# Causal mask of the row-maximum scores rebuilt as one matmul per head with power-of-two bf16 tables, and a shorter source row for the minus-one key row

A Trainium2 kernel in raw Bass, reviewed for correctness before it was run.

## The reference

~~~python
import numpy as np
import jax
import jax.numpy as jnp
def _softmax(x, axis=-1):
    return jax.nn.softmax(x, axis=axis)
def _gelu(x):
    return jax.nn.gelu(x, approximate=True)
def _silu(x):
    return jax.nn.silu(x)
def _sigmoid(x):
    return jax.nn.sigmoid(x)
def _layernorm(x, axis=-1, eps=1e-05):
    m = jnp.mean(x, axis=axis, keepdims=True)
    v = jnp.var(x, axis=axis, keepdims=True)
    return (x - m) / jnp.sqrt(v + eps)
def _scatter_add(tgt, idx, src, axis=0):
    return tgt.at[idx].add(src)
def _segment_sum(src, seg, n):
    return jax.ops.segment_sum(src, seg, n)
kernel_name = 'mk_flamingo_gated_d1_seqx_r8_0f966a'
def setup_inputs(seed: int=0):
    np.random.seed(seed)
    _w = jnp.asarray
    def _rec_inputs():
        import jax
        import jax.numpy as jnp
        _rk = jax.random.key(seed)
        x = -0.0002928 + 1 * jax.random.normal(jax.random.fold_in(_rk, 1), (8, 256, 128), jnp.float32)
        _lenS = 256 - jax.random.randint(jax.random.fold_in(_rk, 7), (8,), 0, max(1, 256 // 4) + 1, jnp.int32)
        _lenS2 = 64 - jax.random.randint(jax.random.fold_in(_rk, 8), (8,), 0, max(1, 64 // 4) + 1, jnp.int32)
        _ctx_1024P = jax.random.normal(jax.random.fold_in(_rk, 11), (8, 16, 128), jnp.float32)
        _ctx_1024c = jax.random.dirichlet(jax.random.fold_in(_rk, 511), 0.3 * jnp.ones((16,), jnp.float32), (8, 64))
        _ctx_1024t = jnp.einsum('bsk,bkd->bsd', _ctx_1024c, _ctx_1024P)
        _ctx_1024t = _ctx_1024t * jax.lax.rsqrt(jnp.mean(jnp.square(_ctx_1024t)) + 1e-12) * 0.953939
        ctx_1024 = 0.000227908 + 0.99994 * (_ctx_1024t + 0.3 * jax.random.normal(jax.random.fold_in(_rk, 611), (8, 64, 128), jnp.float32))
        _g = jax.random.normal(jax.random.fold_in(_rk, 9001), (2, 1), jnp.float32)
        _g = jnp.sign(_g) * jnp.maximum(jnp.abs(_g), 1.0) + (_g == 0) * 1.0
        g_xattn = _g[0]
        g_ffn = _g[1]
        return (x, ctx_1024, g_xattn, g_ffn)
    x, ctx_1024, g_xattn, g_ffn = _rec_inputs()
    def _L0_xattn_setup():
        import jax, jax.numpy as jnp
        import numpy as np
        HEADS = 16
        key = jax.random.key(seed)
        ks = jax.random.split(key, 6)
        b, n, m, dim = (2, 256, 64, 128)
        s = dim ** (-0.5)
        return {'x': jax.random.normal(ks[0], (b, n, dim), jnp.float32), 'mem': jax.random.normal(ks[1], (b, m, dim), jnp.float32), 'Wq': jax.random.normal(ks[2], (dim, dim), jnp.float32) * s, 'Wkv': jax.random.normal(ks[3], (dim, 2 * dim), jnp.float32) * s, 'Wout': jax.random.normal(ks[4], (dim, dim), jnp.float32) * s, 'bout': jnp.zeros((dim,), jnp.float32)}
    _L0_xattn_all = _L0_xattn_setup()
    _L0_xattn_in = {k: v for k, v in _L0_xattn_all.items() if k in ('Wq', 'Wkv', 'Wout', 'bout')}
    del _L0_xattn_all
    def _L0_ffn_setup():
        import jax, jax.numpy as jnp
        import numpy as np
        D = 128
        H = 512
        E = 8
        TOPK = 2
        CAP_F = 1.25
        key = jax.random.key(seed)
        ks = jax.random.split(key, 6)
        sc = 0.02
        return {'x': jax.random.normal(ks[0], (4, 256, D), jnp.float32), 'Wg': jax.random.normal(ks[1], (D, E), jnp.float32) * sc, 'bg': jnp.zeros((E,), jnp.float32), 'W1': jax.random.normal(ks[2], (E, D, H), jnp.float32) * sc, 'W2': jax.random.normal(ks[3], (E, D, H), jnp.float32) * sc, 'W3': jax.random.normal(ks[4], (E, H, D), jnp.float32) * sc}
    _L0_ffn_all = _L0_ffn_setup()
    _L0_ffn_in = {k: v for k, v in _L0_ffn_all.items() if k in ('Wg', 'bg', 'W1', 'W2', 'W3')}
    del _L0_ffn_all
    return {'x': x, 'ctx_1024': ctx_1024, 'g_xattn': g_xattn, 'g_ffn': g_ffn, 'L0_xattn_Wq': _L0_xattn_in['Wq'], 'L0_xattn_Wkv': _L0_xattn_in['Wkv'], 'L0_xattn_Wout': _L0_xattn_in['Wout'], 'L0_xattn_bout': _L0_xattn_in['bout'], 'L0_ffn_Wg': _L0_ffn_in['Wg'], 'L0_ffn_bg': _L0_ffn_in['bg'], 'L0_ffn_W1': _L0_ffn_in['W1'], 'L0_ffn_W2': _L0_ffn_in['W2'], 'L0_ffn_W3': _L0_ffn_in['W3']}
def reference(x, ctx_1024, g_xattn, g_ffn, L0_xattn_Wq, L0_xattn_Wkv, L0_xattn_Wout, L0_xattn_bout, L0_ffn_Wg, L0_ffn_bg, L0_ffn_W1, L0_ffn_W2, L0_ffn_W3):
    import jax
    import jax.numpy as jnp
    def _L0_xattn_ref(x, mem, Wq, Wkv, Wout, bout):
        import jax, jax.numpy as jnp
        import numpy as np
        HEADS = 16
        b, n, dim = x.shape
        h = HEADS
        d = dim // h
        scale = d ** (-0.5)
        mem_len = mem.shape[1]
        q = x @ Wq
        xc = jnp.concatenate((mem, x), axis=1)
        kv = xc @ Wkv
        k, v = jnp.split(kv, 2, axis=-1)
        def to_heads(t):
            bb, nn, _ = t.shape
            return t.reshape(bb, nn, h, d).transpose(0, 2, 1, 3)
        q, k, v = (to_heads(q), to_heads(k), to_heads(v))
        dots = jnp.einsum('bhid,bhjd->bhij', q, k) * scale
        j = dots.shape[-1]
        i_idx = jnp.arange(n)[:, None]
        j_idx = jnp.arange(j)[None, :]
        mask = j_idx > i_idx + mem_len
        dots = jnp.where(mask[None, None], -jnp.inf, dots)
        attn = jax.nn.softmax(dots, axis=-1)
        out = jnp.einsum('bhij,bhjd->bhid', attn, v)
        out = out.transpose(0, 2, 1, 3).reshape(b, n, dim)
        return out @ Wout + bout
    def _L0_ffn_ref(x, Wg, bg, W1, W2, W3):
        import jax, jax.numpy as jnp
        import numpy as np
        D = 128
        H = 512
        E = 8
        TOPK = 2
        CAP_F = 1.25
        b, s, d = x.shape
        xt = x.reshape(-1, d)
        T = xt.shape[0]
        capacity = int(T / E * CAP_F)
        gate_logits = xt @ Wg + bg
        top_v, top_i = jax.lax.top_k(gate_logits, TOPK)
        expert_label = jax.nn.one_hot(top_i, E, dtype=xt.dtype).sum(axis=1)
        seq = jnp.cumsum(expert_label, axis=0) * expert_label
        valid = (seq > 0) & (seq <= capacity)
        slot = (seq - 1.0).astype(jnp.int32)
        flat_idx = jnp.where(valid, jnp.arange(E, dtype=jnp.int32)[None, :] * capacity + slot, E * capacity)
        src = jnp.broadcast_to(xt[:, None, :], (T, E, d)).reshape(-1, d)
        buf = jnp.zeros((E * capacity + 1, d), xt.dtype).at[flat_idx.reshape(-1)].set(src)
        disp = buf[:-1].reshape(E, capacity, d)
        h = jax.nn.silu(jnp.einsum('ecd,edh->ech', disp, W1)) * jnp.einsum('ecd,edh->ech', disp, W2)
        out = jnp.einsum('ech,ehd->ecd', h, W3)
        out_flat = jnp.concatenate([out.reshape(E * capacity, d), jnp.zeros((1, d), xt.dtype)], axis=0)
        all_expert_output = out_flat[flat_idx]
        sel = jnp.take_along_axis(all_expert_output, top_i[:, :, None], axis=1)
        routing_w = jax.nn.softmax(top_v, axis=-1)
        y = (routing_w[:, :, None] * sel).sum(axis=1)
        return y.reshape(b, s, d)
    x = x + jnp.tanh(g_xattn[0]) * _L0_xattn_ref(_layernorm(x, axis=-1), ctx_1024, L0_xattn_Wq, L0_xattn_Wkv, L0_xattn_Wout, L0_xattn_bout)
    x = x + jnp.tanh(g_ffn[0]) * _L0_ffn_ref(_layernorm(x, axis=-1), L0_ffn_Wg, L0_ffn_bg, L0_ffn_W1, L0_ffn_W2, L0_ffn_W3)
    return x
_drawn_inputs = setup_inputs
def setup_inputs(seed=0):
    import zlib
    import numpy as np
    out = dict(_drawn_inputs(seed))
    spreads = {'L0_xattn_bout': (0.0, 0.1), 'L0_ffn_bg': (0.0, 0.8)}
    factors = {'L0_ffn_Wg': 8.0, 'L0_ffn_W1': 8.0, 'L0_ffn_W2': 8.0, 'L0_ffn_W3': 8.0}
    for name, (base, spread) in spreads.items():
        noise = np.random.default_rng([zlib.crc32(name.encode()), seed]).standard_normal(out[name].shape)
        drawn = base * np.exp(spread * noise) if base else spread * noise
        out[name] = jnp.asarray(drawn.astype(out[name].dtype))
    for name, factor in factors.items():
        out[name] = (out[name] * factor).astype(out[name].dtype)
    return out
~~~

## The kernel before

This version passed the check below.

Parts that the change does not touch are left out, as marked.

~~~python
import concourse.bass as bass
from concourse import mybir
from contextlib import ExitStack
def flamingo_gated_block(nc, x, ctx, g_xattn, g_ffn, wq, wk, wv, wout, bout, wg, bg, w1, w2, w3,
                         slots_dram, answers_dram, out):
    fp32, bf16 = mybir.dt.float32, mybir.dt.bfloat16
    i32, u32 = mybir.dt.int32, mybir.dt.uint32
    ALU = mybir.AluOpType
    ACT = mybir.ActivationFunctionType
    AX = mybir.AxisListType
    B, N, D = x.shape
    M = ctx.shape[1]
    HEADS, HD = 16, 8
    PAIRS = HEADS // 2
    UP = 4
    UNITS = 2 * B
    KEYS = M + N
    T = B * N
    TILES = T // 128
    GROUPS = ((0, 1), (1, 1), (2, 2), (4, 2), (6, 2))
    GROUP_OF = [g for g, (_, n) in enumerate(GROUPS) for _ in range(n)]
    STORES = B // 2
    E, _, H = w1.shape
    HC = H // 128
    TOPK = 2
    CAP = int(T / E * 1.25)
    SLOTS = E * CAP
    ST_TILES = (CAP + 127) // 128
    LAST = CAP - 128 * (ST_TILES - 1)
    SCALE = float(HD) ** -0.5
    QROW = 6 * HD
    KROWS = QROW + 1
    QPART = (0, 0, 0, 1, 1, 2)
    KPART = (0, 1, 2, 0, 1, 0)
    VB = 18
    VBLKS = 3 * PAIRS * 2
    VW = 32
    ROW = D + 2
    NEVER = 1 << 22
    MASKED = -1e30
    CLEAR = 5
    EPS = 1e-5
    es = ExitStack()
    with es:
        def sb(name, shape, dt=fp32):
            return es.enter_context(nc.sbuf_tensor(name, shape, dt))
        def sem(name):
            return es.enter_context(nc.semaphore(name))
        PS = es.enter_context(nc.psum_tensor("PS", [128, 8, 512], fp32))
        xs = sb("xs", [128, TILES, D])
        kst = sb("kst", [128, B * PAIRS * KEYS], bf16)
        qst = sb("qst", [128, B * PAIRS * N], bf16)
        pt = sb("pt", [128, 2, 2 * UP, 512])
        vp = sb("vp", [128, B * VBLKS * VB + VW])
        kp = sb("kp", [128, 3, B, KEYS], bf16)
        qp = sb("qp", [128, 3, B, N], bf16)
        wqs = sb("wqs", [128, D])
        wks = sb("wks", [128, D])
        wvs = sb("wvs", [128, D])
        wos = sb("wos", [128, D])
        bb = sb("bb", [128, D])
        minus = sb("minus", [1, PAIRS * KEYS], bf16)
        wgs = sb("wgs", [128, E])
        bg2 = sb("bg2", [128, 2, E])
        gx = sb("gx", [128, 1])
        gf = sb("gf", [128, 1])
        tgx = sb("tgx", [128, 1])
        tgf = sb("tgf", [128, 1])
        ident = sb("ident", [128, 128])
        identb = sb("identb", [128, 128], bf16)
        halves = sb("halves", [128, 2, 128], bf16)
        maskb = sb("maskb", [128, 128], bf16)
        tri = sb("tri", [128, 128], bf16)
        ones = sb("ones", [128, 128], bf16)
        zeros = sb("zeros", [128, 256])
        half = sb("half", [128, 4])
        iotak = sb("iotak", [128, 4, E])
        blank = sb("blank", [128, CLEAR, ROW])
        stats = sb("stats", [128, 4, 6])
        mv = sb("mv", [128, TILES, 2])
        veps = sb("veps", [128, TILES])
        rstd = sb("rstd", [128, TILES])
        mv2 = sb("mv2", [128, 2, 2, 2])
        veps2 = sb("veps2", [128, 2, 2])
        rstd2 = sb("rstd2", [128, 2, 2])
        mxb = sb("mxb", [128, 2, 2, 2, UP], bf16)
        mrow = sb("mrow", [2 * UP, 2, N], bf16)
        work = sb("work", [128, 3 * (N + KEYS)])
        rec = sb("rec", [128, 2, UP, 2])
        rows = sb("rows", [128, B, TOPK, 2, ROW])
        lg = sb("lg", [128, 2, E])
        top = sb("top", [128, 2, 8])
        topi = sb("topi", [128, 2, 8], u32)
        idxf = sb("idxf", [128, 4])
        oh = sb("oh", [128, 4, E])
# ... lines 96 to 107 left out
        ptf = pt[:, 1, :, :].rearrange("p b c -> p (b c)")
        hcat = ptf[:, 0:B * KEYS].rearrange("p (b k) -> p b k", k=KEYS)
        o = B * KEYS
        xn = [ptf[:, o + 2 * D * i:o + 2 * D * i + 2 * D].rearrange("p (t d) -> p t d", d=D) for i in range(2)]
        o += 4 * D
        ctxs = ptf[:, o:o + 4 * D].rearrange("p (t d) -> p t d", d=D)
        rq = [work[:, N * i:N * i + N] for i in range(3)]
        rk = [work[:, 3 * N + KEYS * i:3 * N + KEYS * i + KEYS] for i in range(3)]
        att = work[:, 0:4 * D].rearrange("p (a t d) -> p a t d", a=2, t=2)
        ots = work[:, 2 * N:4 * N].rearrange("p (a n) -> p a n", a=2)
        attT = work[:, 4 * N:5 * N]
        h2t = work[:, 5 * N:6 * N]
        def keys_of(r, g):
            b0, n = GROUPS[g]
            return kst[r, b0 * PAIRS * KEYS:(b0 + n) * PAIRS * KEYS].rearrange("p (g b k) -> p g b k", g=PAIRS, b=n)
        def queries_of(r, g):
            b0, n = GROUPS[g]
            return qst[r, b0 * PAIRS * N:(b0 + n) * PAIRS * N].rearrange("p (g b n) -> p g b n", g=PAIRS, b=n)
        kf = kst[:, :].bitcast(fp32)
        o = 0
# ... lines 128 to 141 left out
        def vblock(b, chunk, pair, par):
            v0 = ((b * 3 + chunk) * 2 * PAIRS + 2 * pair + par) * VB
            return vp[:, v0:v0 + VW]
        def vplaces(p0, p1, b, chunk, n):
            v = vp[p0:p1, (b * 3 + chunk) * 2 * PAIRS * VB:(b * 3 + chunk + n) * 2 * PAIRS * VB]
            return bass.AP(tensor=v.tensor, offset=v.offset,
                           ap=[v.ap[0], [2 * VB, n * PAIRS], [VB + HD + 1, 2], [1, HD]])
        def vones(p0, p1, b, chunk, par, n):
            v = vp[p0:p1, (b * 3 + chunk) * 2 * PAIRS * VB + par * VB + 9 * par + HD:
                   (b * 3 + chunk) * 2 * PAIRS * VB + par * VB + 9 * par + HD + 1]
            return bass.AP(tensor=v.tensor, offset=v.offset,
                           ap=[v.ap[0], [3 * 2 * PAIRS * VB, B - b], [2 * VB, n * PAIRS]])
        w_in = sem("w_in")
        x_in = [sem(f"x_in{g}") for g in range(len(GROUPS))]
# ... lines 156 to 159 left out
        vp_set = sem("vp_set")
        fixed_in = [sem(f"fixed_in{g}") for g in range(len(GROUPS))]
        consts = sem("consts")
        cast = sem("cast")
        bias_scaled = sem("bias_scaled")
# ... lines 165 to 215 left out
        pos_ready = sem("pos_ready")
        wts_done = sem("wts_done")
        dest_ready = sem("dest_ready")
        halfway = sem("halfway")
        sent = [sem(f"sent{i}") for i in range(2)]
        wx_in = [sem(f"wx_in{i}") for i in range(2)]
        w3_in = [sem(f"w3_in{i}") for i in range(2)]
        ex_in = [sem(f"ex_in{e}") for e in range(E)]
        xT_ready = sem("xT_ready")
        xT_done = sem("xT_done")
        h_ready = sem("h_ready")
        gate_done = sem("gate_done")
        hid_done = sem("hid_done")
        yT_ready = sem("yT_ready")
        yT_done = sem("yT_done")
        yo_ready = sem("yo_ready")
        last_ready = sem("last_ready")
        yr_done = sem("yr_done")
        added = sem("added")
        stored = sem("stored")
        S_ROUTE = 7
        S_WTS = 5
        S_STAT = 2 * TILES
        N_CONSTS = 16
        EVERY, BATCHES = range(UNITS), range(B)
        SL = 16
        AT_S1 = -2 * SL
        AT_MAX = -2 * SL + 2
        AT_MT = -SL + 4
        AT_MROW = -SL + 5
        AT_S2 = 0
        AT_EXP = 1
        AT_SEL = (9, 17)
        AT_PV = tuple(SL + 5 + 2 * i for i in range(5))
        AT_OTS = SL + 15
        AT_OT = 2 * SL + 1
        AT_INV = 2 * SL + 3
        AT_NORM = 2 * SL + 4
        AT_ATTT = 2 * SL + 6
        AT_ATTC = 2 * SL + 8
        AT_PROJ = 2 * SL + 10
        AT_X1 = 2 * SL + 12
        AT_STAT = (2 * SL + 13, 2 * SL + 15)
        AT_RSTD = 2 * SL + 15
        AT_TOK = 3 * SL + 2
        AT_H2T = 3 * SL + 6
        AT_H2C = 3 * SL + 8
        AT_LG = 3 * SL + 10
        AT_TOP = (3 * SL + 12, 3 * SL + 13, 3 * SL + 15, 4 * SL, 4 * SL + 1, 4 * SL + 3, 4 * SL + 5, 4 * SL + 6)
        AT_E01 = 4 * SL + 4
        AT_POS = 4 * SL + 13
        AT_DEST = (4 * SL + 8, 4 * SL + 15, 5 * SL, 5 * SL + 1, 5 * SL + 2)
        AT_SENT = (5 * SL + 4, 5 * SL + 6, 5 * SL + 12, 5 * SL + 20)
        LATE = B - 2
        LATE_TOP = tuple(3 * SL + 12 + i // 2 for i in range(8))
        LATE_E01 = 3 * SL + 14
        LATE_POS = 3 * SL + 15
        LATE_DEST = (3 * SL + 15, 4 * SL, 4 * SL + 1, 4 * SL + 1, 4 * SL + 2)
        LATE_SENT = ((4 * SL + 3, 4 * SL + 4, 4 * SL + 20, 4 * SL + 21), (4 * SL + 3, 4 * SL + 4, 4 * SL + 5, 4 * SL + 6))
# ... lines 275 to 277 left out
        def batch_due(tick, slot, at, late_at=None):
            U = due(tick, slot, at)
            if U in EVERY and U % 2 and (late_at is None or U // 2 < LATE):
                return U // 2
            if late_at is not None:
                U = due(tick, slot, late_at)
# ... lines 284 to 286 left out
        O = PS[:, 6, 0:N]
        MT = PS[0:2 * UP, 6, N:2 * N]
        OT = PS[:, 7, 0:N].rearrange("p (t j c) -> p t j c", t=2, j=UP)
        MISC = PS[:, 7, N:2 * N]
        LOGITS = PS[:, 7, 0:2 * E].rearrange("p (t e) -> p t e", e=E)
        POS = PS[:, 7, 2 * E:4 * E].rearrange("p (t e) -> p t e", e=E)
        POS_LATE = PS[:, 0, 0:2 * E].rearrange("p (t e) -> p t e", e=E)
        PT_COLS = ((64, 320, 0), (320, 512, 64), (0, 64, 192))
# ... lines 295 to 324 left out
            eng.wait_ge(stack_in[g], 16 * (24 if g else 16))
            if g == 0:
                eng.wait_ge(stack_pool, 16 * 8)
        @block.sync
        def _(sp):
            def load_tokens(g):
                b0, n = GROUPS[g]
                sp.dma_start(xs[:, 2 * b0:2 * (b0 + n), :], x_tiles(x)[:, 2 * b0:2 * (b0 + n), :]).then_inc(x_in[g], 16)
            load_tokens(0)
            for w, s in ((wq, wqs), (wk, wks)):
                sp.dma_start(s[:, :], w).then_inc(w_in, 16)
            load_tokens(1)
            load_tokens(3)
            load_tokens(4)
            for s, w in ((gx, g_xattn.partition_broadcast(128)), (gf, g_ffn.partition_broadcast(128)), (wgs, wg),
                         (bg2[:, 0, :], bg.partition_broadcast(128)), (bg2[:, 1, :], bg.partition_broadcast(128)),
                         (wos, wout), (bb, bout.partition_broadcast(128))):
                sp.dma_start(s[:, :], w).then_inc(small_in, 16)
            def load_minus(g):
                b0, n = GROUPS[g]
                for par in range(2):
                    mn = minus[:, :]
                    sp.dma_start(kst[64 * par + QROW:64 * par + KROWS, b0 * PAIRS * KEYS:(b0 + n) * PAIRS * KEYS]
                                 .rearrange("p (a k) -> p a k", a=n),
                                 bass.AP(tensor=mn.tensor, offset=mn.offset,
                                         ap=[mn.ap[0], [0, n], [1, PAIRS * KEYS]])).then_inc(fixed_in[g], 16)
            sp.wait_ge(consts, 4)
            load_minus(0)
            load_part(sp, load_q, QPART, 0, 0, stack_in[0])
            load_part(sp, load_k, KPART, 0, 0, stack_in[0])
            load_minus(1)
            load_part(sp, load_q, QPART, 0, 2, stack_in[0])
            load_part(sp, load_k, KPART, 0, 2, stack_in[0])
            load_quarter(sp, 1, 0)
            load_quarter(sp, 1, 2)
            load_minus(2)
            def load_maxima(U):
                gp, i, g0 = place(U)
                sp.wait_ge(mrow_done, U + 1)
                for par in range(2):
                    row = 64 * par + QROW
                    sp.dma_start(queries_of(slice(row, row + 1), gp)[:, g0:g0 + UP, i, :],
                                 mrow[UP * par:UP * par + UP, U % 2, :]).then_inc(m_in[U % 2], 16)
            def load_expert(e):
                if e >= 2:
                    sp.wait_ge(h_ready, HC * (e - 1))
                sp.dma_start(w1s[:, e % 2, :], w1[e]).then_inc(wx_in[e % 2], 16)
                sp.dma_start(w2s[:, e % 2, :], w2[e]).then_inc(wx_in[e % 2], 16)
                if e >= 2:
# ... lines 374 to 380 left out
            for tick in range(-1, UNITS):
# ... lines 382 to 389 left out
                if tick == 9:
                    for g in range(len(GROUPS)):
                        stacked(sp, g)
                        sp.wait_ge(fixed_in[g], 32)
                    load_expert(0)
                    load_expert(1)
# ... lines 396 to 412 left out
        @block.gpsimd
        def _(pool):
            nc.gpsimd.memset(ident[:, :], 0.0).then_inc(consts, 1)
            pool.wait_ge(consts, 1)
            nc.gpsimd.affine_select(out=ident[:, :], in_=ident[:, :], compare_op=ALU.not_equal, fill=1.0, base=0,
                                    pattern=[[-1, 128]], channel_multiplier=1).then_inc(consts, 1)
            nc.gpsimd.memset(half[:, :], -0.5).then_inc(consts, 1)
            nc.gpsimd.memset(minus[:, :], -1.0).then_inc(consts, 1)
            def rstd_of(g):
                b0, n = GROUPS[g]
                t0, t1 = 2 * b0, 2 * (b0 + n)
                pool.wait_ge(stat, 2 * t1)
                nc.gpsimd.tensor_scalar(veps[:, t0:t1], mv[:, t0:t1, 1], 1.0, EPS, ALU.mult, ALU.add
                                        ).then_inc(eps_added, 1)
                pool.wait_ge(eps_added, g + 1)
                nc.gpsimd.tensor_tensor(rstd[:, t0:t1], veps[:, t0:t1], half[:, 0:t1 - t0], ALU.pow
                                        ).then_inc(rstd_ready, 1)
            def third_parts(b):
                pool.wait_ge(q2_done, b + 1)
                nc.gpsimd.tensor_tensor(qp[:, 2, b, :], rq[b % 3], qp[:, 1, b, :], ALU.subtract).then_inc(q3_done, 1)
                pool.wait_ge(k2_done, b + 1)
                nc.gpsimd.tensor_tensor(kp[:, 2, b, :], rk[b % 3], kp[:, 1, b, :], ALU.subtract).then_inc(k3_done, 1)
            rstd_of(0)
            nc.gpsimd.memset(maskb[:, :], 0.0).then_inc(consts, 1)
            nc.gpsimd.memset(ones[:, :], 1.0).then_inc(consts, 1)
            nc.gpsimd.memset(halves[:, :, :], 0.0).then_inc(consts, 1)
            nc.gpsimd.memset(blank[:, :, :], 0.0).then_inc(consts, 1)
            rstd_of(1)
            pool.wait_ge(consts, 8)
            for i, p0 in enumerate((0, 64)):
                if i:
                    pool.wait_ge(consts, 10)
                mv_, hv = maskb[p0:p0 + 64, :], halves[p0:p0 + 64, :, :]
                nc.gpsimd.affine_select(out=mv_, in_=mv_, compare_op=ALU.is_ge, fill=MASKED, base=0,
                                        pattern=[[-1, 128]], channel_multiplier=1).then_inc(consts, 1)
                nc.gpsimd.affine_select(out=hv, in_=hv, compare_op=ALU.not_equal, fill=1.0, base=0,
                                        pattern=[[64, 2], [-1, 128]], channel_multiplier=1).then_inc(consts, 1)
            pool.wait_ge(consts, 12)
            pool.wait_ge(vp_zeroed, 2)
            for par in range(2):
                nc.gpsimd.memset(vones(0, 128, 0, 0, par, 2), 1.0).then_inc(vp_set, 1)
            pool.wait_ge(vp_set, 2)
            for par in range(2):
                nc.gpsimd.memset(vones(64, 128, 0, 2, par, 1), 1.0).then_inc(vp_set, 1)
            pool.wait_ge(vp_set, 4)
            rstd_of(2)
            load_part(pool, load_q, QPART, 0, 1, stack_pool)
            rstd_of(3)
            load_part(pool, load_k, KPART, 0, 1, stack_pool)
            third_parts(0)
            rstd_of(4)
            for b in range(1, B):
                third_parts(b)
            nc.gpsimd.affine_select(out=tri[:, :], in_=ones[:, :], compare_op=ALU.is_ge, fill=0.0, base=0,
                                    pattern=[[1, 128]], channel_multiplier=-1).then_inc(consts, 1)
            nc.gpsimd.iota(iotak[:, :, :], pattern=[[0, 4], [1, E]], base=0, channel_multiplier=0,
                           allow_small_or_imprecise_dtypes=True).then_inc(consts, 1)
            nc.gpsimd.iota(rows[:, :, :, :, D:D + 1].rearrange("p b k t c -> p (b k t) c").bitcast(i32),
                           pattern=[[2 * 128, B], [0, TOPK], [128, 2], [0, 1]], base=0,
                           channel_multiplier=1).then_inc(consts, 1)
            nc.gpsimd.iota(blank[:, :, D:D + 1].bitcast(i32), pattern=[[0, CLEAR], [0, 1]], base=NEVER,
                           channel_multiplier=0).then_inc(consts, 1)
            pool.wait_ge(small_in, 16 * 7)
            pool.wait_ge(tanh_done, 1)
            nc.gpsimd.tensor_scalar(bb[:, :], bb[:, :], tgx[:, 0:1], None, ALU.mult).then_inc(bias_scaled, 1)
            def add_bias(b):
                if b == 0:
                    pool.wait_ge(bias_scaled, 1)
                    pool.wait_ge(xn_ready, B)
                bv = bb[:, :]
                xv = xs[:, 2 * b:2 * b + 2, :]
                nc.gpsimd.tensor_tensor(xv, xv, bass.AP(tensor=bv.tensor, offset=bv.offset,
                                                        ap=[bv.ap[0], [0, 2], [1, D]]), ALU.add
                                        ).then_inc(bias_added, 1)
            def clear_slots(n):
                if n == 0:
                    pool.wait_ge(consts, N_CONSTS)
                nc.gpsimd.dma_start(slots_dram.rearrange("(p n) c -> p n c", p=128)[:, CLEAR * n:CLEAR * n + CLEAR, :],
                                    blank[:, :, :]).then_inc(dram_zero, 16)
            def select(U, i):
                pool.wait_ge(exp_done, 2 * UP * U + UP * (i + 1))
                v = pt[:, U % 2, UP * i:UP * i + UP, :]
                last = v[:, :, 0:128].rearrange("p h (c q) -> p h c q", c=2)
                nc.gpsimd.affine_select(out=last, in_=last, compare_op=ALU.is_ge, fill=0.0, base=64,
                                        pattern=[[0, UP], [0, 2], [1, 64]], channel_multiplier=-1).then_inc(sel_done, 1)
                mid = v[:, :, 320:448]
                nc.gpsimd.affine_select(out=mid, in_=mid, compare_op=ALU.is_ge, fill=0.0, base=0,
                                        pattern=[[0, UP], [1, 128]], channel_multiplier=-1).then_inc(sel_done, 1)
            def norm_batch(b):
                pool.wait_ge(stat, S_STAT + 4 * (b + 1))
                nc.gpsimd.tensor_scalar(veps2[:, b % 2, :], mv2[:, b % 2, :, 1], 1.0, EPS, ALU.mult, ALU.add
                                        ).then_inc(eps_added, 1)
                pool.wait_ge(eps_added, len(GROUPS) + b + 1)
                nc.gpsimd.tensor_tensor(rstd2[:, b % 2, :], veps2[:, b % 2, :], half[:, 0:2], ALU.pow
                                        ).then_inc(rstd_ready, 1)
            def send_rows(b, n):
                k, t = n // 2, n % 2
                if n == 0:
                    if b == 0:
                        pool.wait_ge(dram_zero, 16 * (SLOTS // 128 // CLEAR))
                    pool.wait_ge(dest_ready, b + 1)
                    pool.wait_ge(row1_done, b + 1)
                nc.gpsimd.indirect_dma_start(
                    out=slots_dram, out_offset=bass.IndirectOffsetOnAxis(
                        ap=dest[:, b % 2, 2 * t + k:2 * t + k + 1], axis=0),
                    in_=rows[:, b, k, t, :], in_offset=None,
                    bounds_check=SLOTS - 1, oob_is_err=False).then_inc(sent[b % 2], 16)
            for tick in range(-1, UNITS + 7):
                for slot in range(SL):
# ... lines 522 to 538 left out
            for e in range(E):
                if e == 0:
                    pool.wait_ge(stored, 16 * STORES)
                else:
                    pool.wait_ge(added, 16 * ST_TILES * e)
                for s in range(ST_TILES):
                    pool.wait_ge(yr_done, ST_TILES * e + s + 1)
                    n = 128 if s < ST_TILES - 1 else LAST
                    nc.gpsimd.indirect_dma_start(
                        out=tokens, out_offset=bass.IndirectOffsetOnAxis(
                            ap=ex[0:n, e, s, D:D + 1].bitcast(u32), axis=0),
                        in_=yr[0:n, e % 2, s, :], in_offset=None,
                        bounds_check=T - 1, oob_is_err=False, compute_op=ALU.add).then_inc(added, 16)
        @block.scalar
        def _(act):
# ... lines 554 to 561 left out
            nc.scalar.copy(vp[:, v0:].rearrange("p (a c) -> p a c", a=16),
                           bass.AP(tensor=zv.tensor, offset=zv.offset, ap=[zv.ap[0], [0, 16], [1, nz]])
                           ).then_inc(vp_zeroed, 1)
            act.wait_ge(ctxT_ready, 1)
            nc.scalar.copy(hcat[:, :, 0:M], PS[:, 7, :].rearrange("p (b m) -> p b m", m=M)).then_inc(ctxT_done, 1)
            def tokens_turned(b):
                act.wait_ge(tr_ready, b + 1)
                nc.scalar.copy(hcat[:, b, M:KEYS], PS[:, b % 2, 0:N]).then_inc(hT_ready, 1)
            tokens_turned(0)
            tokens_turned(1)
            for b in range(B):
                act.wait_ge(q_ready, b + 1)
                nc.scalar.copy(qp[:, 0, b, :], PS[:, 2 + b % 2, 0:N]).then_inc(q1_done, 1)
                act.wait_ge(k_ready, b + 1)
                nc.scalar.copy(kp[:, 0, b, :], PS[:, 4 + b % 2, 0:KEYS]).then_inc(k1_done, 1)
                act.wait_ge(rq_done, b + 1)
                nc.scalar.copy(qp[:, 1, b, :], rq[b % 3]).then_inc(q2_done, 1)
# ... lines 579 to 665 left out
        def _(dve):
# ... lines 667 to 688 left out
            def parts(b):
# ... lines 690 to 695 left out
                if b >= 3:
                    dve.wait_ge(k3_done, b - 2)
                nc.vector.tensor_tensor(rk[b % 3], PS[:, 4 + b % 2, 0:KEYS], kp[:, 0, b, :], ALU.subtract
                                        ).then_inc(rk_done, 1)
            def second_part(b):
# ... lines 701 to 729 left out
            def normalize(V):
# ... lines 731 to 734 left out
                for t in range(2):
                    rv = rec[:, t, :, :]
                    c = nc.vector.tensor_tensor(
                        att[:, b % 2, t, 2 * HD * g0:2 * HD * (g0 + UP)].rearrange("p (j q d) -> p j q d", q=2, d=HD),
                        OT[:, t, :, 0:2 * HD + 2].rearrange("p j (q d) -> p j q d", q=2)[:, :, :, 0:HD],
                        bass.AP(tensor=rv.tensor, offset=rv.offset, ap=[rv.ap[0], [2, UP], [1, 2], [0, HD]]),
                        ALU.mult)
                c.then_inc(att_done, 1)
            def tokens_norm(b, step):
                base = S_STAT + 4 * b
                if step == 0:
                    dve.wait_ge(y_ready, b + 1)
# ... lines 747 to 756 left out
                if step == 2:
                    for i in range(2):
                        dve.wait_ge(stat, base + i + 1)
                        nc.vector.bn_aggr(mv2[:, b % 2, i, :], stats[:, i, :]).then_inc(stat, 1)
            def tokens_out(b):
# ... lines 762 to 766 left out
            def top_two(b, step):
# ... lines 768 to 786 left out
                if step == 4:
                    if b == 0:
                        dve.wait_ge(consts, N_CONSTS)
                    dve.wait_ge(route, r + 4)
                    iv = idxf[:, :]
                    nc.vector.tensor_tensor(oh[:, :, :], iotak[:, :, :],
                                            bass.AP(tensor=iv.tensor, offset=iv.offset, ap=[iv.ap[0], [1, 4], [0, E]]),
                                            ALU.is_equal).then_inc(route, 1)
                if step == 5:
# ... lines 796 to 811 left out
            def destinations(b, step):
# ... lines 813 to 816 left out
                if step == 1:
# ... lines 818 to 821 left out
                    nc.vector.tensor_tensor(ohp[:, :, :].rearrange("p (t k) e -> p t k e", k=TOPK),
                                            bass.AP(tensor=pv.tensor, offset=pv.offset,
                                                    ap=[pv.ap[0], [E, 2], [0, TOPK], [1, E]]),
                                            oh[:, :, :].rearrange("p (t k) e -> p t k e", k=TOPK),
                                            ALU.mult).then_inc(wts_done, 1)
# ... lines 827 to 888 left out
        def _(pe):
            def transpose(src, n, bank):
                for i in range(n):
                    c = nc.tensor.transpose(PS[:, bank, 128 * i:128 * i + 128], src[:, i, :], ident[:, :])
                return c
            def turn_tokens_in(b):
# ... lines 895 to 897 left out
                transpose(xn[b % 2], 2, b % 2).then_inc(tr_ready, 1)
            pe.wait_ge(consts, 2)
            pe.wait_ge(ctx_in, 16)
            transpose(ctxs, 4, 7).then_inc(ctxT_ready, 1)
# ... lines 902 to 905 left out
            for b in range(B):
                pe.wait_ge(hT_ready, b + 1)
                if b >= 2:
                    pe.wait_ge(rq_done, b - 1)
                nc.tensor.matmul(PS[:, 2 + b % 2, 0:N], wqs[:, :], hcat[:, b, M:KEYS], start=True, stop=True
                                 ).then_inc(q_ready, 1)
                if b >= 2:
                    pe.wait_ge(rk_done, b - 1)
                nc.tensor.matmul(PS[:, 4 + b % 2, 0:KEYS], wks[:, :], hcat[:, b, :], start=True, stop=True
                                 ).then_inc(k_ready, 1)
                if b >= 2:
                    pe.wait_ge(v_done, b - 1)
                for i, k0 in enumerate((0, 128, 192)):
                    c = nc.tensor.matmul(PS[:, 6 + b % 2, 128 * i:128 * i + 128], hcat[:, b, k0:k0 + 128], wvs[:, :],
                                         start=True, stop=True)
                c.then_inc(v_ready, 1)
                if b + 2 < B:
                    turn_tokens_in(b + 2)
            def keep_active(bank, n):
                ov = ones[:, :]
                for _ in range(n):
                    nc.tensor.matmul(PS[:, bank, :], ones[:, :],
                                     bass.AP(tensor=ov.tensor, offset=ov.offset, ap=[ov.ap[0], [0, 4], [1, 128]]),
                                     start=True, stop=True)
            def scores(U, p):
                gp, i, g0 = place(U)
                n = UP * U + p
                if p == 0 and U % 2 == 0 and i == 0:
                    stacked(pe, gp)
                if n >= 2:
                    pe.wait_ge(max_done, n - 1)
                a = 2 * (n % 2)
                heads = []
                for par in range(2):
                    heads.append((PS[:, a + par, :], slice(64 * par, 64 * par + QROW), slice(64 * par, 64 * par + 64)))
                for bank, r, _ in heads:
                    nc.tensor.matmul(bank[:, 0:192], queries_of(r, gp)[:, g0 + p, i, 0:128],
                                     keys_of(r, gp)[:, g0 + p, i, 0:192], start=True, stop=False)
                for bank, r, _ in heads:
                    nc.tensor.matmul(bank[:, 192:512], queries_of(r, gp)[:, g0 + p, i, 128:256],
                                     keys_of(r, gp)[:, g0 + p, i, :], start=False, stop=False)
                for bank, _, h in heads:
                    mk = maskb[h, :]
                    dst = bank[:, 64:192]
                    nc.tensor.matmul(bass.AP(tensor=dst.tensor, offset=dst.offset, ap=[dst.ap[0], [320, 2], [1, 128]]),
                                     halves[h, 0, :],
                                     bass.AP(tensor=mk.tensor, offset=mk.offset, ap=[mk.ap[0], [0, 2], [1, 128]]),
                                     start=False, stop=False)
                for bank, _, h in heads:
                    mk = maskb[h, 0:64]
                    dst = bank[:, 128:192]
                    c = nc.tensor.matmul(bass.AP(tensor=dst.tensor, offset=dst.offset,
                                                 ap=[dst.ap[0], [320, 2], [1, 64]]),
                                         halves[h, 1, :],
                                         bass.AP(tensor=mk.tensor, offset=mk.offset, ap=[mk.ap[0], [0, 2], [1, 64]]),
                                         start=False, stop=True)
                c.then_inc(s_ready, 1)
            def scores_t(U, p, par):
                gp, i, g0 = place(U)
                if p == 0 and par == 0:
                    pe.wait_ge(m_in[U % 2], 32 * (U // 2 + 1))
                    pe.wait_ge(fixed_in[gp], 32)
                n = UP * U + p
                if n >= 1:
                    pe.wait_ge(exp_done, 2 * n - 1 + par)
                r = slice(64 * par, 64 * par + KROWS)
                for k0, (c0, c1, q0) in zip((0, 128, 192), PT_COLS):
                    c = nc.tensor.matmul(PS[:, 4 + par, c0:c1], keys_of(r, gp)[:, g0 + p, i, k0:k0 + 128],
                                         queries_of(r, gp)[:, g0 + p, i, q0:N], start=True, stop=True)
                c.then_inc(st_ready, 1)
            def values(V, step):
                b, g0 = V // 2, UP * (V % 2)
                if step == 0:
                    pe.wait_ge(sel_done, 4 * V + 3)
                if step == 2:
                    pe.wait_ge(sel_done, 4 * V + 4)
                if step == 0:
                    if V >= 1:
# ... lines 984 to 1041 left out
                pe.wait_ge(h2T_done, b + 1)
                for t in range(2):
                    c = nc.tensor.matmul(LOGITS[:, t, :], h2t[:, 128 * t:128 * t + 128], wgs[:, :],
                                         start=True, stop=True)
                c.then_inc(lg_ready, 1)
            def positions(b):
                if b == 0:
                    pe.wait_ge(consts, N_CONSTS)
                pe.wait_ge(lab_ready, b + 1)
                pe.wait_ge(route, S_ROUTE * b)
                if b < LATE:
                    pe.wait_ge(x1_done, b + 2)
                elif b > LATE:
                    pe.wait_ge(wts_done, S_WTS * (b - 1) + 3)
                else:
                    pe.wait_ge(max_done, UP * UNITS)
                pos = positions_at(b)
                cur, rn = lab[:, b % 2, :, :], run[:, b % 2, :]
                nc.tensor.matmul(pos[:, 0, :], tri[:, :], cur[:, 0, :], start=True, stop=False)
                nc.tensor.matmul(pos[:, 0, :], ones[:, :], rn, start=False, stop=True)
                nc.tensor.matmul(pos[:, 1, :], tri[:, :], cur[:, 1, :], start=True, stop=False)
                nc.tensor.matmul(pos[:, 1, :], ones[:, :], cur[:, 0, :], start=False, stop=False)
                nc.tensor.matmul(pos[:, 1, :], ones[:, :], rn, start=False, stop=True).then_inc(pos_ready, 1)
            pe.wait_ge(consts, 12)
            pe.wait_ge(cast, 1)
            pe.wait_ge(rq_done, B)
            pe.wait_ge(rk_done, B)
            for tick in range(-2, UNITS + 7):
                for slot in range(SL):
                    for p in range(UP):
                        if (U := due(tick, slot, AT_S2 + 4 * p)) in EVERY:
                            scores_t(U, p, 0)
                        if (U := due(tick, slot, AT_S1 + 4 * p)) in EVERY:
                            scores(U, p)
                        if (U := due(tick, slot, AT_S2 + 4 * p)) in EVERY:
                            scores_t(U, p, 1)
                    if tick <= 0 and slot % 4 == 0:
                        if tick == -2 and slot == 0:
                            pe.wait_ge(v_done, B)
                        keep_active(7, 2 if tick == 0 else 1)
                    if UNITS - 2 <= tick < UNITS + 3 and slot % 4 == 0:
                        if tick == UNITS - 2 and slot == 0:
                            pe.wait_ge(max_done, UP * UNITS)
                        keep_active(1, 2)
                    if (U := due(tick, slot, AT_MT)) in EVERY:
                        maxima_t(U)
                    for step in range(5):
# ... lines 1089 to 1168 left out
    return nc
def x_tiles(ap):
    return ap.rearrange("b (t p) d -> p (b t) d", p=128)
def kernel(x, ctx_1024, g_xattn, g_ffn, L0_xattn_Wq, L0_xattn_Wkv, L0_xattn_Wout, L0_xattn_bout,
           L0_ffn_Wg, L0_ffn_bg, L0_ffn_W1, L0_ffn_W2, L0_ffn_W3):
# ... lines 1174 to 1180 left out
    ins = {"x": x, "ctx": ctx_1024, "g_xattn": g_xattn, "g_ffn": g_ffn, "wq": by_parity(L0_xattn_Wq),
           "wk": by_parity(wkv[:, :128]), "wv": wkv[:, 128:], "wout": L0_xattn_Wout, "bout": L0_xattn_bout,
           "wg": L0_ffn_Wg, "bg": L0_ffn_bg, "w1": L0_ffn_W1, "w2": L0_ffn_W2, "w3": L0_ffn_W3}
    nc = _bacc.Bacc("TRN2", target_bir_lowering=False, num_devices=1)
    arrays, args = {}, {}
    for name, a in ins.items():
        a = _np.ascontiguousarray(a)
        arrays[f"in_{name}"] = a
        args[name] = nc.dram_tensor(f"in_{name}", a.shape, _mybir.dt.from_np(a.dtype), kind="ExternalInput").ap()
    fp32 = _mybir.dt.float32
    args["slots_dram"] = nc.dram_tensor("slots", (8 * 320, 130), fp32, kind="Internal").ap()
    args["answers_dram"] = nc.dram_tensor("answers", (2 * 2048, 128), fp32, kind="Internal").ap()
    args["out"] = nc.dram_tensor("out_0", (8, 256, 128), fp32, kind="ExternalOutput").ap()
# ... lines 1194 to 1197 left out
~~~

## The change

The scores that feed the row maxima were masked with two matmuls per head, one for each 64-query half of the 128-token diagonal block. The new version packs two queries into each of the 64 contraction rows: `qmask` holds `EVEN` or `ODD` per query and `kmask` holds 0, `NEXT` or `BEYOND` per key, so that a single product is negligible for allowed keys and hugely negative for later ones. This saves two matmuls per head pair. The constant row `minus` also shrinks to one key row, which the DMA repeats for every pair and batch.

~~~diff
--- before.py
+++ after.py
@@ -36,9 +36,9 @@
     VBLKS = 3 * PAIRS * 2
     VW = 32
     ROW = D + 2
     NEVER = 1 << 22
-    MASKED = -1e30
+    EVEN, ODD, NEXT, BEYOND = 2.0 ** 100, 2.0 ** 24, -2.0 ** -50, -2.0 ** 26
     CLEAR = 5
     EPS = 1e-5
     es = ExitStack()
     with es:
@@ -58,19 +58,19 @@
         wks = sb("wks", [128, D])
         wvs = sb("wvs", [128, D])
         wos = sb("wos", [128, D])
         bb = sb("bb", [128, D])
-        minus = sb("minus", [1, PAIRS * KEYS], bf16)
+        minus = sb("minus", [1, KEYS], bf16)
         wgs = sb("wgs", [128, E])
         bg2 = sb("bg2", [128, 2, E])
         gx = sb("gx", [128, 1])
         gf = sb("gf", [128, 1])
         tgx = sb("tgx", [128, 1])
         tgf = sb("tgf", [128, 1])
         ident = sb("ident", [128, 128])
         identb = sb("identb", [128, 128], bf16)
-        halves = sb("halves", [128, 2, 128], bf16)
-        maskb = sb("maskb", [128, 128], bf16)
+        qmask = sb("qmask", [128, 128], bf16)
+        kmask = sb("kmask", [128, 128], bf16)
         tri = sb("tri", [128, 128], bf16)
         ones = sb("ones", [128, 128], bf16)
         zeros = sb("zeros", [128, 256])
         half = sb("half", [128, 4])
@@ -235,9 +235,9 @@
         stored = sem("stored")
         S_ROUTE = 7
         S_WTS = 5
         S_STAT = 2 * TILES
-        N_CONSTS = 16
+        N_CONSTS = 20
         EVERY, BATCHES = range(UNITS), range(B)
         SL = 16
         AT_S1 = -2 * SL
         AT_MAX = -2 * SL + 2
@@ -344,11 +344,11 @@
                 b0, n = GROUPS[g]
                 for par in range(2):
                     mn = minus[:, :]
                     sp.dma_start(kst[64 * par + QROW:64 * par + KROWS, b0 * PAIRS * KEYS:(b0 + n) * PAIRS * KEYS]
-                                 .rearrange("p (a k) -> p a k", a=n),
+                                 .rearrange("p (a k) -> p a k", k=KEYS),
                                  bass.AP(tensor=mn.tensor, offset=mn.offset,
-                                         ap=[mn.ap[0], [0, n], [1, PAIRS * KEYS]])).then_inc(fixed_in[g], 16)
+                                         ap=[mn.ap[0], [0, n * PAIRS], [1, KEYS]])).then_inc(fixed_in[g], 16)
             sp.wait_ge(consts, 4)
             load_minus(0)
             load_part(sp, load_q, QPART, 0, 0, stack_in[0])
             load_part(sp, load_k, KPART, 0, 0, stack_in[0])
@@ -432,23 +432,28 @@
                 nc.gpsimd.tensor_tensor(qp[:, 2, b, :], rq[b % 3], qp[:, 1, b, :], ALU.subtract).then_inc(q3_done, 1)
                 pool.wait_ge(k2_done, b + 1)
                 nc.gpsimd.tensor_tensor(kp[:, 2, b, :], rk[b % 3], kp[:, 1, b, :], ALU.subtract).then_inc(k3_done, 1)
             rstd_of(0)
-            nc.gpsimd.memset(maskb[:, :], 0.0).then_inc(consts, 1)
+            nc.gpsimd.memset(qmask[:, :], 0.0).then_inc(consts, 1)
             nc.gpsimd.memset(ones[:, :], 1.0).then_inc(consts, 1)
-            nc.gpsimd.memset(halves[:, :, :], 0.0).then_inc(consts, 1)
+            nc.gpsimd.memset(kmask[:, :], BEYOND).then_inc(consts, 1)
             nc.gpsimd.memset(blank[:, :, :], 0.0).then_inc(consts, 1)
             rstd_of(1)
             pool.wait_ge(consts, 8)
-            for i, p0 in enumerate((0, 64)):
-                if i:
-                    pool.wait_ge(consts, 10)
-                mv_, hv = maskb[p0:p0 + 64, :], halves[p0:p0 + 64, :, :]
-                nc.gpsimd.affine_select(out=mv_, in_=mv_, compare_op=ALU.is_ge, fill=MASKED, base=0,
-                                        pattern=[[-1, 128]], channel_multiplier=1).then_inc(consts, 1)
-                nc.gpsimd.affine_select(out=hv, in_=hv, compare_op=ALU.not_equal, fill=1.0, base=0,
-                                        pattern=[[64, 2], [-1, 128]], channel_multiplier=1).then_inc(consts, 1)
+            def masks(p0, step):
+                qv, kv = qmask[p0:p0 + 64, :], kmask[p0:p0 + 64, :]
+                nc.gpsimd.affine_select(out=qv, in_=qv, compare_op=ALU.not_equal, fill=(EVEN, ODD)[step], base=step,
+                                        pattern=[[-1, 128]], channel_multiplier=2).then_inc(consts, 1)
+                nc.gpsimd.affine_select(out=kv, in_=kv, compare_op=ALU.is_ge, fill=(NEXT, 0.0)[step], base=step - 2,
+                                        pattern=[[1, 128]], channel_multiplier=-2).then_inc(consts, 1)
+            masks(0, 0)
+            pool.wait_ge(consts, 10)
+            masks(0, 1)
             pool.wait_ge(consts, 12)
+            masks(64, 0)
+            pool.wait_ge(consts, 14)
+            masks(64, 1)
+            pool.wait_ge(consts, 16)
             pool.wait_ge(vp_zeroed, 2)
             for par in range(2):
                 nc.gpsimd.memset(vones(0, 128, 0, 0, par, 2), 1.0).then_inc(vp_set, 1)
             pool.wait_ge(vp_set, 2)
@@ -944,21 +949,14 @@
                 for bank, r, _ in heads:
                     nc.tensor.matmul(bank[:, 192:512], queries_of(r, gp)[:, g0 + p, i, 128:256],
                                      keys_of(r, gp)[:, g0 + p, i, :], start=False, stop=False)
                 for bank, _, h in heads:
-                    mk = maskb[h, :]
+                    mk = kmask[h, :]
                     dst = bank[:, 64:192]
-                    nc.tensor.matmul(bass.AP(tensor=dst.tensor, offset=dst.offset, ap=[dst.ap[0], [320, 2], [1, 128]]),
-                                     halves[h, 0, :],
-                                     bass.AP(tensor=mk.tensor, offset=mk.offset, ap=[mk.ap[0], [0, 2], [1, 128]]),
-                                     start=False, stop=False)
-                for bank, _, h in heads:
-                    mk = maskb[h, 0:64]
-                    dst = bank[:, 128:192]
                     c = nc.tensor.matmul(bass.AP(tensor=dst.tensor, offset=dst.offset,
-                                                 ap=[dst.ap[0], [320, 2], [1, 64]]),
-                                         halves[h, 1, :],
-                                         bass.AP(tensor=mk.tensor, offset=mk.offset, ap=[mk.ap[0], [0, 2], [1, 64]]),
+                                                 ap=[dst.ap[0], [320, 2], [1, 128]]),
+                                         qmask[h, :],
+                                         bass.AP(tensor=mk.tensor, offset=mk.offset, ap=[mk.ap[0], [0, 2], [1, 128]]),
                                          start=False, stop=True)
                 c.then_inc(s_ready, 1)
             def scores_t(U, p, par):
                 gp, i, g0 = place(U)
@@ -1061,9 +1059,9 @@
                 nc.tensor.matmul(pos[:, 0, :], ones[:, :], rn, start=False, stop=True)
                 nc.tensor.matmul(pos[:, 1, :], tri[:, :], cur[:, 1, :], start=True, stop=False)
                 nc.tensor.matmul(pos[:, 1, :], ones[:, :], cur[:, 0, :], start=False, stop=False)
                 nc.tensor.matmul(pos[:, 1, :], ones[:, :], rn, start=False, stop=True).then_inc(pos_ready, 1)
-            pe.wait_ge(consts, 12)
+            pe.wait_ge(consts, 16)
             pe.wait_ge(cast, 1)
             pe.wait_ge(rq_done, B)
             pe.wait_ge(rk_done, B)
             for tick in range(-2, UNITS + 7):
~~~

## The check

The check is the build for the chip, then a run in the instruction-level simulator with its race detector on. The run must end, and the outputs must be finite and agree with the reference within bounds. The ways it can end:

A. it passes
B. a data race: two accesses to the same memory (SBUF, PSUM or DRAM) that nothing orders, a PSUM bank conflict among them
C. a semaphore race: a wait that different increments can meet, or an increment or clear that is not ordered with a wait and can change what the wait sees
D. deadlock or hang: instructions wait on each other for ever, whether the build finds the cycle, the simulator stops, or the run times out
E. NaN or inf turns up in an output or on the way
F. wrong values: finite, but they differ from the reference by more than the check allows
G. a read of memory that was never written or still holds another tile's data, or an access out of bounds
H. the build refuses the kernel: no space, an operand or instruction that the hardware rules do not allow, or a check of the builder such as low-precision accumulation
I. the chip stops the program with an error

## The review, before the run

**Mask algebra (highest risk).** `qmask` is filled where `step + 2p - i == 0`, so row p holds 2^100 at query 2p and 2^24 at query 2p+1. In `kmask`, step 0 keeps `BEYOND` for j >= 2p+2 and writes `NEXT` below that. Step 1 keeps j >= 2p+1 and writes 0 below. Row p is therefore 0 for j <= 2p, -2^-50 at j = 2p+1, and -2^26 from 2p+2 on.

- Even query 2p: j <= 2p gives 0, j = 2p+1 gives -2^50, later keys give -2^126.
- Odd query 2p+1: j <= 2p gives 0, j = 2p+1 gives -2^-26, later keys give -2^50.

Every masked key is strongly negative. The one allowed key that is touched moves by about 1.5e-8. Each query has one nonzero row, so the sum over 64 rows adds only zeros.

**Range.** -2^126 is about -8.5e37, inside fp32, and adding a score keeps it finite. All four constants are powers of two, exact in bf16. Every row keeps at least 64 memory keys, so no maximum comes from a masked column. These scores feed only the maxima. The probabilities come from `scores_t`, whose causal zeros come from `select`, so a small change in the maximum cancels in the normalisation.

**Second half of the partitions.** `masks(64, step)` uses the same bases as `masks(0, step)`, which needs the channel index to count from the slice start. The removed loop over `(0, 64)` made the same assumption. If it were wrong, odd heads would take a maximum over unmasked keys, which is a harmless stabiliser for scores of this size.

**PSUM.** The single matmul writes columns 64:192 and 384:512 of the bank, the token columns of the two diagonal blocks (192 + 64 + 128 = 384). The first score matmul has `start=True` on the bank. The second fills 192:512 with `start=False`. The mask then accumulates on columns already written, as the Trainium skill's "PSUM — Partial Sum Buffer" describes. Other columns never saw `stop=True` in the earlier version either. The last matmul still carries `s_ready`, and both heads' matmuls finish in order.

**Semaphore counts.** `consts` reaches 8 after ident (2), `half`, `minus`, `qmask`, `ones`, `kmask`, `blank`. Four `masks` calls add two each, giving 10, 12, 14 and 16. `tri`, `iotak` and the two row-number iotas give 20, which equals `N_CONSTS`. PE's `pe.wait_ge(consts, 16)` covers all eight selects. SP's wait for 4 still means `minus` is written, and the `ident` wait for 2 is unchanged.

**Pool ordering.** The Trainium skill's "GPSIMD Engine Reference" says consecutive Pool instructions are not a barrier between cores. `wait_ge(consts, 8)` orders the memsets before step 0. The waits for 10 and 14 order step 0 before step 1 on each half. The halves are disjoint, and `tri` reads `ones` after 16.

**Deadlock.** Reaching 16 needs only `rstd_of(0)` and `rstd_of(1)`, the same prerequisites as reaching 12 before. No new cross-engine wait appears.

**The `minus` DMA.** The destination is `[1, n*8, 320]` and the source is `[mn.ap[0], [0, n * PAIRS], [1, KEYS]]`. Both hold n·2560 elements. The source reads 320 elements, exactly the new tile. The zero step is only on the source, and the earlier code already used one for n = 2. Runs are 640 bytes. Two DMAs per group still give `fixed_in` 32. Every destination element gets -1, so the order of pairs and batches does not matter.

**Space and operands.** SBUF use falls. Stationary `[64, 128]` and moving `[64, 2, 128]` start at the same partition, 0 or 64, as before.

**Least trusted place.** The magnitude of `EVEN * BEYOND`, two binades below fp32 overflow, together with unseen lines that might still name `maskb`, `halves` or an old `consts` count. Every visible use was updated.

A 94%, B 1%, C 1%, D 1%, E 1%, F 1%, G 0.5%, H 0.5%, I 0%.

Forecast: A

## The result

The version passed the check. It also gave the right result on a Trainium2 chip.

## An earlier try

An earlier version of this change failed with a data race:

~~~text
RaceCondition: Serialization hazard (Pool instruction with Q7 core 4 reading SBUF partitions 64-79 then Pool instruction with Q7 core 0 reading SBUF partitions 64-79): the earlier instruction is Pool instruction #17 and engine Pool is only synchronized with Pool instructions through #16 when the current instruction issues; two Q7 cores both reading, or both writing, the same 16 SBUF partitions at the same time can corrupt data and hang the Pool engine (seen on trn2 hardware). Make the Pool engine wait for the earlier instruction's completion before it issues the current one.
Earlier instruction:
I-408 :  PL TensorTensor wait:S[eps_added]>=2 out=[dt.float32@rstd_set+2:[[16, 128], [1, 2]]] in=[dt.float32@veps_set+2:[[16, 128], [1, 2]], dt.float32@half_set:[[4, 128], [1, 2]]] op=AluOpType.pow  update:S[rstd_ready]++1
Current instruction:
I-416 :  PL TensorScalarAffineSelect out=[dt.bfloat16@qmask_set+8192:[[128, 64], [1, 128]]] in=[R[Pool_val_1904214016_417], dt.bfloat16@qmask_set+8192:[[128, 64], [1, 128]]] base=0 pattern=[[-1, 128]] channel_multiplier=2 compare_op=AluOpType.not_equal fill_value=nan  update:S[consts]++1
~~~

From that version to this one:

~~~diff
--- before.py
+++ after.py
@@ -433,31 +433,32 @@
                 pool.wait_ge(k2_done, b + 1)
                 nc.gpsimd.tensor_tensor(kp[:, 2, b, :], rk[b % 3], kp[:, 1, b, :], ALU.subtract).then_inc(k3_done, 1)
             rstd_of(0)
             nc.gpsimd.memset(qmask[:, :], 0.0).then_inc(consts, 1)
             nc.gpsimd.memset(ones[:, :], 1.0).then_inc(consts, 1)
             nc.gpsimd.memset(kmask[:, :], BEYOND).then_inc(consts, 1)
             nc.gpsimd.memset(blank[:, :, :], 0.0).then_inc(consts, 1)
             rstd_of(1)
             pool.wait_ge(consts, 8)
-            for p0 in (0, 64):
+            def masks(p0, step):
                 qv, kv = qmask[p0:p0 + 64, :], kmask[p0:p0 + 64, :]
-                nc.gpsimd.affine_select(out=qv, in_=qv, compare_op=ALU.not_equal, fill=EVEN, base=0,
+                nc.gpsimd.affine_select(out=qv, in_=qv, compare_op=ALU.not_equal, fill=(EVEN, ODD)[step], base=step,
                                         pattern=[[-1, 128]], channel_multiplier=2).then_inc(consts, 1)
-                nc.gpsimd.affine_select(out=kv, in_=kv, compare_op=ALU.is_ge, fill=NEXT, base=-2,
+                nc.gpsimd.affine_select(out=kv, in_=kv, compare_op=ALU.is_ge, fill=(NEXT, 0.0)[step], base=step - 2,
                                         pattern=[[1, 128]], channel_multiplier=-2).then_inc(consts, 1)
+            masks(0, 0)
+            pool.wait_ge(consts, 10)
+            masks(0, 1)
             pool.wait_ge(consts, 12)
-            for p0 in (0, 64):
-                qv, kv = qmask[p0:p0 + 64, :], kmask[p0:p0 + 64, :]
-                nc.gpsimd.affine_select(out=qv, in_=qv, compare_op=ALU.not_equal, fill=ODD, base=1,
-                                        pattern=[[-1, 128]], channel_multiplier=2).then_inc(consts, 1)
-                nc.gpsimd.affine_select(out=kv, in_=kv, compare_op=ALU.is_ge, fill=0.0, base=-1,
-                                        pattern=[[1, 128]], channel_multiplier=-2).then_inc(consts, 1)
+            masks(64, 0)
+            pool.wait_ge(consts, 14)
+            masks(64, 1)
+            pool.wait_ge(consts, 16)
             pool.wait_ge(vp_zeroed, 2)
             for par in range(2):
                 nc.gpsimd.memset(vones(0, 128, 0, 0, par, 2), 1.0).then_inc(vp_set, 1)
             pool.wait_ge(vp_set, 2)
             for par in range(2):
                 nc.gpsimd.memset(vones(64, 128, 0, 2, par, 1), 1.0).then_inc(vp_set, 1)
             pool.wait_ge(vp_set, 4)
             rstd_of(2)
             load_part(pool, load_q, QPART, 0, 1, stack_pool)
~~~

## Why

**Pool ordering decides, and the earlier try shows it.** The earlier try ran the step-0 selects for both halves with only `pool.wait_ge(consts, 8)` in front. It failed on I-416, whose operand `qmask_set+8192` is 64 rows of 128, so it is the first select of the trip `p0 = 64`.

The other party is I-408, the `pow` of `rstd_of(1)`, which covers 128 partitions. The tool has core 4 reading partitions 64-79 for the `pow` and core 0 reading the same partitions for the select. An instruction that starts at partition 64 is thus served from core 0.

Nothing ordered the two:

- `pool.wait_ge(eps_added, g + 1)` covers Pool instructions through #16. The `pow` is #17.
- `pool.wait_ge(consts, 8)` is met by `blank` and the constants before it, all issued before `rstd_of(1)`.
- The tool therefore reports synchronisation "only ... through #16".

The clash is over partitions shared by two cores, not over shared data. `qmask` and `veps` are different tensors.

**What the passing version orders.** `masks(0, 0)` starts at partition 0, and the tool raised nothing for a select there after the same `pow`. `pool.wait_ge(consts, 10)` then waits for both of its selects, which are Pool instructions later than #17. `pool.wait_ge(consts, 12)` stands directly before `masks(64, 0)`.

By this count the wait for 10 already puts the `pow` ahead of the upper half. Whether 12 could be dropped alone is not run. The old loop had the same guard, `if i: pool.wait_ge(consts, 10)`, and the earlier try lost it.

After the upper half, `pool.wait_ge(consts, 16)` comes before the full-width `vones` memsets. Those would otherwise meet the same core overlap in the other direction (not run).

**Counts.** There are eight increments before the masks, eight selects and four later constants, which makes 20 = `N_CONSTS`. With `N_CONSTS` left at 16, the `consts` waits of `positions` and the `oh` compare would be met by the mask selects and would no longer cover `tri` and `iotak`. With PE's wait left at 12, that wait would no longer cover `qmask[64:128]`; the order would rest on other waits, such as `pe.wait_ge(rk_done, B)`, since DVE's `rk` waits for `k3_done`, which Pool raises after its wait for 16. Neither slip was run.

**Numbers.** Row p of `kmask` is 0 up to key 2p, -2^-50 at 2p+1 and -2^26 beyond. Times 2^100 for query 2p this gives -2^50 and -2^126. Times 2^24 for query 2p+1 it gives -2^-26 on its own allowed key and -2^50 later. All are finite in fp32. A `BEYOND` of -2^30 would give -2^130, past the fp32 range (not run).

Positive signs would put 2^50 or 2^126 into the maximum of each row that has a masked key in its diagonal block, the exponentials of that row would underflow, and its sum would be zero (not run).

**The `minus` DMA.** The source pattern `[0, n * PAIRS], [1, KEYS]` reads only the 320 elements that now exist. The old `[1, PAIRS * KEYS]` on the shorter tile would have run past its end (not run).

**What stays open.** The scores masked here feed only the maxima, and the causal zeros of the probabilities come from `select`. A partly missing mask could cancel in the normalisation. The pass shows that the outputs are within bounds on the inputs of the check; it does not prove every mask entry. The printed `fill_value=nan` in I-416 is unexplained. The select also shows a register operand, and the final results are right.

## On a chip

The chip run gave the right result, but one run does not exclude a timing-dependent clash between Q7 cores. The tool message says such overlap was seen on trn2 hardware to corrupt data and hang the Pool engine, and the Trainium skill's "GPSIMD Engine Reference" says consecutive Pool instructions are no barrier between cores. For the order of `pow` and upper-half selects, the assurance rests on the waits in the code.

## The review in hindsight

The forecast was right. The recount of `consts` and the mask algebra were sound and closed the places where a slip would have been easy.

One step is true but incomplete: "The halves are disjoint". It closes the Pool question by data alone. The review credits the waits for 10 and 14 with ordering step 0 before step 1, and never asks what orders the upper half against the full-width `pow` in `rstd_of(1)`. The earlier try failed exactly there.

The removed line `if i: pool.wait_ge(consts, 10)` was the clue. It guarded a half that needed no data from the first half, which suggests another purpose. Noting that `wait_ge(consts, 8)` is met by instructions older than the `pow` would have shown what the wait for 10 also orders.

## What to carry to other kernels

When GPSIMD instructions change from all 128 partitions to a slice that starts higher, or back, check for a completion wait between them, even when the tensors differ. A wait met by one Pool instruction's increment says nothing by itself about Pool instructions issued after that one, so look for later instructions that carry another semaphore. Before removing a wait that guards no visible data dependence, find out what else it orders.
